# Regrouping the GpSimd-pooled scan states into pairs, with one GpSimd multiply per pair and resized rings and lags

A Trainium2 kernel in raw Bass, reviewed for correctness before it was run.

## The reference

~~~python
import numpy as np
import jax
import jax.numpy as jnp
def _softmax(x, axis=-1):
    return jax.nn.softmax(x, axis=axis)
def _gelu(x):
    return jax.nn.gelu(x, approximate=True)
def _silu(x):
    return jax.nn.silu(x)
def _sigmoid(x):
    return jax.nn.sigmoid(x)
def _layernorm(x, axis=-1, eps=1e-05):
    m = jnp.mean(x, axis=axis, keepdims=True)
    v = jnp.var(x, axis=axis, keepdims=True)
    return (x - m) / jnp.sqrt(v + eps)
def _scatter_add(tgt, idx, src, axis=0):
    return tgt.at[idx].add(src)
def _segment_sum(src, seg, n):
    return jax.ops.segment_sum(src, seg, n)
kernel_name = 'mk_prb_d1_jaxref_r4_49d362'
def setup_inputs(seed: int=0):
    np.random.seed(seed)
    _w = jnp.asarray
    def _L0_attn_setup():
        import jax, jax.numpy as jnp
        import numpy as np
        from functools import partial
        H = 512
        DI = 1024
        N = 16
        K = 4
        R = 128
        B = 2
        L = 256
        def _silu(v):
            return v * jax.nn.sigmoid(v)
        def _mamba_fwd(x, Win, Wconv, bconv, Wx, Wdt, bdt, Wout, A_log, D):
            sg = jax.lax.stop_gradient
            proj = jnp.einsum('blh,eh->bel', x, Win)
            hs, gate = (proj[:, :DI], proj[:, DI:])
            hs = jax.lax.conv_general_dilated(hs, Wconv, window_strides=(1,), padding=[(K - 1, 0)], dimension_numbers=('NCH', 'OIH', 'NCH'), feature_group_count=DI)
            hs = _silu(hs + bconv[None, :, None])
            ssm_p = jnp.einsum('bdl,pd->blp', hs, Wx)
            dt_in, Bm, Cm = (ssm_p[..., :R], ssm_p[..., R:R + N], ssm_p[..., R + N:])
            dt = jax.nn.softplus(jnp.einsum('blr,dr->bld', dt_in, Wdt) + bdt)
            dt = jnp.transpose(dt, (0, 2, 1))
            A = -jnp.exp(A_log)
            dA = jnp.exp(A[None, :, None, :] * dt[:, :, :, None])
            dBu = sg(dt[:, :, :, None] * Bm[:, None, :, :]) * hs[:, :, :, None]
            dA = sg(dA)
            Cm = sg(Cm)
            xs = (jnp.transpose(dA, (2, 0, 1, 3)), jnp.transpose(dBu, (2, 0, 1, 3)), jnp.transpose(Cm, (1, 0, 2)))
            h0 = jnp.zeros((x.shape[0], DI, N), jnp.float32)
            def step(h, inp):
                dA_t, dBu_t, C_t = inp
                h = dA_t * h + dBu_t
                y = jnp.einsum('bdn,bn->bd', h, C_t)
                return (h, y)
            _, ys = jax.lax.scan(step, h0, xs)
            y = jnp.transpose(ys, (1, 2, 0))
            y = y + hs * D[None, :, None]
            y = y * _silu(gate)
            y = y / 2.0 + sg(y / 2.0)
            return jnp.einsum('bdl,hd->blh', y, Wout)
        key = jax.random.key(seed)
        ks = jax.random.split(key, 10)
        s = 0.02
        return {'x': jax.random.normal(ks[0], (B, L, H), jnp.float32), 'Win': jax.random.normal(ks[1], (2 * DI, H), jnp.float32) * s, 'Wconv': jax.random.normal(ks[2], (DI, 1, K), jnp.float32) * 0.2, 'bconv': jax.random.normal(ks[3], (DI,), jnp.float32) * 0.1, 'Wx': jax.random.normal(ks[4], (R + 2 * N, DI), jnp.float32) * s, 'Wdt': jax.random.normal(ks[5], (DI, R), jnp.float32) * s, 'bdt': jax.random.normal(ks[6], (DI,), jnp.float32) * 0.1, 'Wout': jax.random.normal(ks[7], (H, DI), jnp.float32) * s, 'A_log': jnp.log(jnp.broadcast_to(jnp.arange(1, N + 1, dtype=jnp.float32), (DI, N))), 'D': jnp.ones((DI,), jnp.float32)}
    _L0_attn_in = _L0_attn_setup()
    def _L0_ffn_setup():
        import jax, jax.numpy as jnp
        import numpy as np
        BF16 = jnp.bfloat16
        E4M3 = jnp.float8_e4m3fn
        FEATURES = 512
        HIDDEN = 2048
        B, S = (4, 512)
        def _qdot(x, w, out_dtype=BF16):
            return jnp.dot(x.astype(E4M3), w.astype(E4M3), preferred_element_type=out_dtype)
        key = jax.random.key(seed)
        k1, k2, k3 = jax.random.split(key, 3)
        x = jax.random.normal(k1, (B, S, FEATURES), dtype=BF16)
        w_gating = jax.random.normal(k2, (2, FEATURES, HIDDEN), dtype=jnp.float32) / np.sqrt(FEATURES)
        w_linear = jax.random.normal(k3, (HIDDEN, FEATURES), dtype=jnp.float32) / np.sqrt(HIDDEN)
        return {'x': x, 'w_gating': w_gating, 'w_linear': w_linear}
    _L0_ffn_in = _L0_ffn_setup()
    _d = {'L0_attn_x': _L0_attn_in['x'], 'L0_attn_Win': _L0_attn_in['Win'], 'L0_attn_Wconv': _L0_attn_in['Wconv'], 'L0_attn_bconv': _L0_attn_in['bconv'], 'L0_attn_Wx': _L0_attn_in['Wx'], 'L0_attn_Wdt': _L0_attn_in['Wdt'], 'L0_attn_bdt': _L0_attn_in['bdt'], 'L0_attn_Wout': _L0_attn_in['Wout'], 'L0_attn_A_log': _L0_attn_in['A_log'], 'L0_attn_D': _L0_attn_in['D'], 'L0_ffn_w_gating': _L0_ffn_in['w_gating'], 'L0_ffn_w_linear': _L0_ffn_in['w_linear']}
    _x0 = _d['L0_attn_x']
    _d['L0_attn_x'] = jax.random.normal(jax.random.fold_in(jax.random.key(seed), 1), (4, 512, 512), dtype=_x0.dtype)
    del _x0
    return _d
def reference(L0_attn_x, L0_attn_Win, L0_attn_Wconv, L0_attn_bconv, L0_attn_Wx, L0_attn_Wdt, L0_attn_bdt, L0_attn_Wout, L0_attn_A_log, L0_attn_D, L0_ffn_w_gating, L0_ffn_w_linear):
    def _L0_attn_ref(x, Win, Wconv, bconv, Wx, Wdt, bdt, Wout, A_log, D):
        import jax, jax.numpy as jnp
        import numpy as np
        from functools import partial
        H = 512
        DI = 1024
        N = 16
        K = 4
        R = 128
        B = 2
        L = 256
        def _silu(v):
            return v * jax.nn.sigmoid(v)
        def _mamba_fwd(x, Win, Wconv, bconv, Wx, Wdt, bdt, Wout, A_log, D):
            sg = jax.lax.stop_gradient
            proj = jnp.einsum('blh,eh->bel', x, Win)
            hs, gate = (proj[:, :DI], proj[:, DI:])
            hs = jax.lax.conv_general_dilated(hs, Wconv, window_strides=(1,), padding=[(K - 1, 0)], dimension_numbers=('NCH', 'OIH', 'NCH'), feature_group_count=DI)
            hs = _silu(hs + bconv[None, :, None])
            ssm_p = jnp.einsum('bdl,pd->blp', hs, Wx)
            dt_in, Bm, Cm = (ssm_p[..., :R], ssm_p[..., R:R + N], ssm_p[..., R + N:])
            dt = jax.nn.softplus(jnp.einsum('blr,dr->bld', dt_in, Wdt) + bdt)
            dt = jnp.transpose(dt, (0, 2, 1))
            A = -jnp.exp(A_log)
            dA = jnp.exp(A[None, :, None, :] * dt[:, :, :, None])
            dBu = sg(dt[:, :, :, None] * Bm[:, None, :, :]) * hs[:, :, :, None]
            dA = sg(dA)
            Cm = sg(Cm)
            xs = (jnp.transpose(dA, (2, 0, 1, 3)), jnp.transpose(dBu, (2, 0, 1, 3)), jnp.transpose(Cm, (1, 0, 2)))
            h0 = jnp.zeros((x.shape[0], DI, N), jnp.float32)
            def step(h, inp):
                dA_t, dBu_t, C_t = inp
                h = dA_t * h + dBu_t
                y = jnp.einsum('bdn,bn->bd', h, C_t)
                return (h, y)
            _, ys = jax.lax.scan(step, h0, xs)
            y = jnp.transpose(ys, (1, 2, 0))
            y = y + hs * D[None, :, None]
            y = y * _silu(gate)
            y = y / 2.0 + sg(y / 2.0)
            return jnp.einsum('bdl,hd->blh', y, Wout)
        return _mamba_fwd(x, Win, Wconv, bconv, Wx, Wdt, bdt, Wout, A_log, D)
    def _L0_ffn_ref(x, w_gating, w_linear):
        import jax, jax.numpy as jnp
        import numpy as np
        BF16 = jnp.bfloat16
        E4M3 = jnp.float8_e4m3fn
        FEATURES = 512
        HIDDEN = 2048
        B, S = (4, 512)
        def _qdot(x, w, out_dtype=BF16):
            return jnp.dot(x.astype(E4M3), w.astype(E4M3), preferred_element_type=out_dtype)
        ff_gate = _qdot(x, w_gating[0])
        gate_value = jax.nn.gelu(ff_gate)
        ff1 = _qdot(x, w_gating[1])
        activations = gate_value * ff1
        outputs = _qdot(activations, w_linear)
        return outputs
    x = L0_attn_x
    xn = _layernorm(x, axis=-1)
    x = x + _L0_attn_ref(xn, L0_attn_Win, L0_attn_Wconv, L0_attn_bconv, L0_attn_Wx, L0_attn_Wdt, L0_attn_bdt, L0_attn_Wout, L0_attn_A_log, L0_attn_D) + _L0_ffn_ref(xn, L0_ffn_w_gating, L0_ffn_w_linear)
    return x
_drawn_inputs = setup_inputs
def setup_inputs(seed=0):
    import zlib
    import numpy as np
    out = dict(_drawn_inputs(seed))
    spreads = {'L0_attn_D': (1.0, 0.2)}
    factors = {}
    for name, (base, spread) in spreads.items():
        noise = np.random.default_rng([zlib.crc32(name.encode()), seed]).standard_normal(out[name].shape)
        drawn = base * np.exp(spread * noise) if base else spread * noise
        out[name] = jnp.asarray(drawn.astype(out[name].dtype))
    for name, factor in factors.items():
        out[name] = (out[name] * factor).astype(out[name].dtype)
    return out
~~~

## The kernel before

This version passed the check below.

Parts that the change does not touch are left out, as marked.

~~~python
from collections import namedtuple
from contextlib import ExitStack
import concourse.bass as bass
from concourse import mybir
F32 = mybir.dt.float32
F32R = mybir.dt.float32r
BF16 = mybir.dt.bfloat16
FP8 = mybir.dt.float8e4
U8 = mybir.dt.uint8
ALU = mybir.AluOpType
ACT = mybir.ActivationFunctionType
P = 128
B, L, H = 4, 512, 512
DI, N, TAPS, R = 1024, 16, 4, 128
HID = 2048
T = B * L
HT = H // P
LT = L // P
KU = DI // P
EPS = 1e-5
FP8_MAX = 240.0
Z_CAP = 30.0
C_TAP, C_BCONV, C_BDT, C_D, NCOL = 0, 4, 5, 6, 7
CHUNK = 2048
CHUNKS = (2 * H // P * HID + HID // P * H) // CHUNK
CHUNKS_PER_B = CHUNKS // B
NS = 2
G = N // NS
G_AHEAD = G - 2
G_PER_B = G_AHEAD // (B - 1)
SLOTS = 4
WINS = 4
DTS = 4
SWITCH, GATED, GELU, SKIP = 6, 7, 1, 12
DBUS = 8
FIVE, FOUR = (1, 4, 7, 9, 12), (1, 4, 8, 12)
POOLED = (FIVE,) * KU
POOL_LAG, PE_LAG = 3, 4
HPS, PRODS = 5, 8
EARLY = 6
class Ring:
    def __init__(self, states, size):
        self.size, self.order = size, [(k, n) for k in range(KU) for n in states[k]]
        self.total = len(self.order)
    def slot(self, k, n):
        return self.order.index((k, n)) % self.size
    def count(self, b, k, n):
        return b * self.total + self.order.index((k, n)) + 1
    def until(self, b, k, n=0):
        return b * self.total + sum(at < (k, n) for at in self.order)
    def slot_left(self, b, k, n):
        i = self.order.index((k, n))
        if i >= self.size:
            return b * self.total + i - self.size + 1 + self.total
        return b * self.total + max(j for j, at in enumerate(self.order) if j % self.size == i % self.size) + 1
OWN = tuple(tuple(n for n in range(N) if n not in POOLED[k]) for k in range(KU))
PROD, HP = Ring(OWN, PRODS), Ring(POOLED, HPS)
ADDED = [{n: [m for m in POOLED[k] if min(m + PE_LAG, N - 1) == n] for n in range(N)} for k in range(KU)]
BANKS = 2
HIDS = (3, 3, 3, 3, 4)
FFN_UNITS, MOST = len(HIDS), max(HIDS)
FFN, FFN_COPIED = (5, 5, 5, 5, 4), (10, 10, 10, 10, 8)
OUT_B, OUT_B_COPIED = (11, -3, -3, -3), {(1, 3): 0, (1, 8): 1, (2, 8): 2, (3, 8): 3}
GATE = (12, 11, 11, 11, 12, 12, 12, 3)
OUT_A_LIN = {4: (), 5: (("out_a", 0, -3), ("out_a", 1, 3), ("lin", 0, 6), ("lin", 1, 9)),
             6: (("out_a", 2, -3), ("out_a", 3, 4), ("lin", 2, 7)), 7: (("lin", 3, 6),)}
MADE = {group[:2]: k for k in OUT_A_LIN for group in OUT_A_LIN[k]}
OUT_A_COPIED = {(5, 8): 0, (5, 11): 1, (6, 8): 2, (6, 13): 3}
LIN_COPIED = {(5, 14): 0, (6, 1): 1, (6, 15): 2, (7, 14): 3}
GELU_USED, PORT_GIVEN = 4, 4
BACK = 4
MORE = {("out_a", 2): 5, ("out_a", 3): 6}
LAST = {8: ((1, 4),), 9: ((1, 5), (1, 6)), 11: ((0, 4), (0, 5)), 12: ((0, 6),), 13: ((2, 5),), 14: ((2, 6),), 15: ((3, 6),)}
StageA = namedtuple("StageA", "sync gpsimd vector scalar tensor all_stored")
StageB = namedtuple("StageB", "sync gpsimd vector scalar tensor head_start skip_term")
def build(nc, x, xT, win_hs, win_gate, wdt, wx, cols, alog, wffn, wout, outT):
    dram = [nc.dram_tensor(name, shape, dt, kind="Internal").ap() for name, shape, dt in (
        ("xnT_d", [B, P, HT * L], F32), ("xn8_d", [B, P, HT * L], U8), ("unit_d", [B * KU, P, 3 * L], F32),
        ("bc_d", [B, 2 * N, L], F32), ("w8_d", [CHUNKS, P, CHUNK], U8))]
    with ExitStack() as both:
        ident = both.enter_context(nc.sbuf_tensor("ident", [P, P], F32))
        neg_a = both.enter_context(nc.sbuf_tensor("neg_a", [P, KU, N], F32))
        skip = both.enter_context(nc.sbuf_tensor("skip", [P, KU, 1], F32))
        b_head = both.enter_context(nc.sbuf_tensor("b_head", [P, G_AHEAD * NS, L], F32))
        c_head = both.enter_context(nc.sbuf_tensor("c_head", [P, G_AHEAD * NS, L], F32))
        unit = both.enter_context(nc.sbuf_tensor("unit", [P, 2, 3, L], F32))
        b_head_loaded = both.enter_context(nc.semaphore("b_head_loaded"))
        c_loaded = [both.enter_context(nc.semaphore(f"c_loaded{g}")) for g in range(G)]
        unit_loaded = [both.enter_context(nc.semaphore(f"unit_loaded{i}")) for i in range(2)]
        ahead = b_head, c_head, unit, b_head_loaded, c_loaded, unit_loaded
        def sem(name):
            return both.enter_context(nc.semaphore(name))
        handed = namedtuple("Handed", "proj_ready conv_ready dt_ready stored")(
            sem("proj_ready"), sem("conv_ready"), sem("dt_ready"), sem("stored"))
        first = stage_a(nc, x, win_hs, wx, wdt, cols, alog, wffn, ident, neg_a, skip, ahead, dram, sem, handed)
        second = stage_b(nc, xT, win_gate, wout, outT, ident, neg_a, skip, ahead, dram, sem, handed)
        block = both.enter_context(nc.Block())
        @block.sync
        def _(sp):
            first.sync(sp)
            second.sync(sp, first.all_stored)
        @block.gpsimd
        def _(pool):
            first.gpsimd(pool, second.head_start)
            second.gpsimd(pool)
        @block.vector
        def _(dve):
            first.vector(dve)
            second.vector(dve)
        @block.scalar
        def _(act):
            first.scalar(act, second.skip_term)
            second.scalar(act)
        @block.tensor
        def _(pe):
            first.tensor(pe)
            second.tensor(pe)
def stage_a(nc, x, win_hs, wx, wdt, cols, alog, wffn, ident, neg_a, skip, ahead, dram, sem, handed):
    xnT_d, xn8_d, unit_d, bc_d, w8_d = dram
    b_head, c_head, unit, b_head_loaded, c_loaded, unit_loaded = ahead
    with ExitStack() as ctx:
        def sb(name, shape, dt=F32):
            return ctx.enter_context(nc.sbuf_tensor(name, shape, dt))
        def ps(name, shape):
            return ctx.enter_context(nc.psum_tensor(name, shape, F32))
        win_hi = sb("win_hi", [P, KU, HT * P], F32R)
        win_lo = sb("win_lo", [P, KU, HT * P], F32R)
        xnT_hi = sb("xnT_hi", [P, HT, L], F32R)
        xnT_lo = sb("xnT_lo", [P, HT, L], F32R)
        xnT = sb("xnT", [P, HT, L])
        xn8 = sb("xn8", [P, HT, L], U8)
        win_rest = sb("win_rest", [P, 2, HT * P])
        wx_hi = sb("wx_hi", [P, KU, R], F32R)
        wx_lo = sb("wx_lo", [P, KU, R], F32R)
        wbc = sb("wbc", [P, KU, 2, 2 * N], F32R)
        conv = sb("conv", [P, 2, L])
        hs_hi = sb("hs_hi", [P, 2, L], F32R)
        hs_lo = sb("hs_lo", [P, 2, L], F32R)
        x_rest = c_head
        stats = sb("stats", [P, LT, 6])
        moments = sb("moments", [P, LT, 2])
        vare, sd, rstd, newton = (sb(n, [P, LT]) for n in ("vare", "sd", "rstd", "newton"))
        cols_sb = sb("cols_sb", [P, KU, NCOL])
        unit_rows = unit[:, :, :, :].rearrange("p i w l -> p (i w) l")
        xn = unit_rows[:, 0:LT, :]
        win_sb = [unit_rows[:, LT, :], unit_rows[:, LT + 1, :], win_rest[:, 0, :], win_rest[:, 1, :]]
        wdt_sb = sb("wdt_sb", [P, DI])
        hs = sb("hs", [P, KU, L])
        dtin = sb("dtin", [P, L])
        bc = sb("bc", [2 * N, L])
        bc_low = sb("bc_low", [2 * N, L])
        soft = sb("soft", [P, 3, L])
        dt_du = sb("dt_du", [P, DTS, 2, L])
        wf = sb("wf", [P, CHUNK])
        wx_sb = wf[:, 0:KU * (R + 2 * N)].rearrange("p (k r) -> p k r", k=KU)
        w8 = sb("w8", [P, CHUNK], U8)
        tp = [ps(f"tp{i}", [P, L]) for i in range(2)]
        proj = [ps(f"proj{i}", [P, L]) for i in range(3)]
        dt_ps = ps("dt_ps", [P, L])
        bc_ps = ps("bc_ps", [P, L])
        z_bank = [ps("z_ps", [P, L]), dt_ps, bc_ps]
        ident_zero, ident_ready = sem("ident_zero"), sem("ident_ready")
        const_loaded, wdt_loaded = sem("const_loaded"), sem("wdt_loaded")
        alog_loaded, neg_a_ready = sem("alog_loaded"), sem("neg_a_ready")
        x_loaded, x_rest_loaded = sem("x_loaded"), sem("x_rest_loaded")
        var_ready, sd_ready = sem("var_ready"), sem("sd_ready")
        xn_ready, xn_used = sem("xn_ready"), sem("xn_used")
        tp_ready, xnT_ready, xnT_stored = sem("tp_ready"), sem("xnT_ready"), sem("xnT_stored")
        xn8_ready = sem("xn8_ready")
        xn8_stored = sem("xn8_stored")
        wf_loaded, w8_ready, w8_stored = sem("wf_loaded"), sem("w8_ready"), sem("w8_stored")
        win_loaded, win_split = [sem(f"win_loaded{i}") for i in range(WINS)], sem("win_split")
        win_hi_ready, wx_hi_ready, wx_split = sem("win_hi_ready"), sem("wx_hi_ready"), sem("wx_split")
        lo_ready = sem("lo_ready")
        hs_hi_ready, hs_lo_ready, ssm_summed = sem("hs_hi_ready"), sem("hs_lo_ready"), sem("ssm_summed")
        proj_ready, conv_ready, dt_ready = handed.proj_ready, handed.conv_ready, handed.dt_ready
        tap_ready, hs_ready = sem("tap_ready"), sem("hs_ready")
        hs_stored = [sem(f"hs_stored{i}") for i in range(2)]
        dtin_copied, bc_copied, bc_stored = sem("dtin_copied"), sem("bc_copied"), sem("bc_stored")
        bc_low_copied = sem("bc_low_copied")
        dt_mm, z_ready, exp_done, soft_ready = sem("dt_mm"), sem("z_ready"), sem("exp_done"), sem("soft_ready")
        du_ready = sem("du_ready")
        dt_du_stored = [sem(f"dt_du_stored{i}") for i in range(DTS)]
        dve_done = sem("dve_done")
        waited = sem("waited")
# ... lines 186 to 191 left out
        def sync_a(sp):
# ... lines 193 to 195 left out
            def load_x(b):
                tiles = x_rest[:, (b - 1) * LT:b * LT, :] if b else xn
                sp.dma_start(tiles, x[b * L:(b + 1) * L, :].rearrange("(t p) h -> p t h", p=P)
                             ).then_inc(x_rest_loaded if b else x_loaded, 16)
            def load_chunk(c):
# ... lines 201 to 274 left out
        def gpsimd_a(pool, head_start):
            nc.gpsimd.memset(ident[:, :], 0.0).then_inc(ident_zero, 1)
            pool.wait_ge(ident_zero, 1)
            nc.gpsimd.affine_select(out=ident[:, :], in_=ident[:, :], compare_op=ALU.not_equal, fill=1.0,
                                    base=0, pattern=[[-1, P]], channel_multiplier=1).then_inc(ident_ready, 1)
            for k in range(KU):
                pool.wait_ge(win_hi_ready, k + 1)
                nc.gpsimd.tensor_tensor(win_lo[:, k, :], win_sb[k % WINS], win_hi[:, k, :], ALU.subtract).then_inc(win_split, 1)
                if k == WINS:
                    pool.wait_ge(wx_hi_ready, 1)
                    nc.gpsimd.tensor_tensor(wx_lo[:, :, :], wx_sb[:, :, 0:R], wx_hi[:, :, :], ALU.subtract)
                    nc.gpsimd.tensor_tensor(wbc[:, :, 1, :], wx_sb[:, :, R:], wbc[:, :, 0, :], ALU.subtract).then_inc(wx_split, 1)
            def body(b, last):
                for k in range(KU):
                    pool.wait_ge(hs_hi_ready, b * KU + k + 1)
                    pool.wait_ge(ssm_summed, b * KU + k + 1)
                    nc.gpsimd.tensor_tensor(hs_lo[:, k % 2, :], hs[:, k, :], hs_hi[:, k % 2, :], ALU.subtract).then_inc(hs_lo_ready, 1)
                if last:
                    head_start(pool)
                for k in range(KU):
                    pool.wait_ge(dt_ready, b * KU + k + 1 + KU)
                    nc.gpsimd.tensor_tensor(dt_du[:, k % DTS, 1, :], dt_du[:, k % DTS, 0, :], hs[:, k, :], ALU.mult).then_inc(du_ready, 1)
            run_batches(pool, body)
        def vector_a(dve):
            LN_LINKS, CONV_LINKS = 7, TAPS - 2
# ... lines 300 to 313 left out
            def normalise(b, x_tile):
                dve.wait_ge(sd_ready, b + 1)
                link(nc.vector.reciprocal(rstd[:, :], sd[:, :]))
                link(nc.vector.tensor_tensor(newton[:, :], rstd[:, :], rstd[:, :], ALU.mult))
                link(nc.vector.tensor_tensor(newton[:, :], newton[:, :], vare[:, :], ALU.mult))
                link(nc.vector.tensor_scalar(newton[:, :], newton[:, :], -0.5, 1.5, ALU.mult, ALU.add))
                link(nc.vector.tensor_tensor(rstd[:, :], rstd[:, :], newton[:, :], ALU.mult))
                for t in range(LT):
                    ins = nc.vector.tensor_scalar(xn[:, t, :], x_tile(t), moments[:, t, 0:1], rstd[:, t:t + 1],
                                                  ALU.subtract, ALU.mult)
                ins.then_inc(xn_ready, 1)
            def low_tiles(b, first, last):
# ... lines 326 to 339 left out
            def convolve(b, k):
                dve.wait_ge(tap_ready, b * KU + k + 1)
                for back in range(1, TAPS):
                    ins = nc.vector.scalar_tensor_tensor(
                        out=conv[:, k % 2, back:L], in0=proj[k % 3][:, 0:L - back],
                        scalar=cols_sb[:, k, C_TAP + TAPS - 1 - back:C_TAP + TAPS - back],
                        in1=conv[:, k % 2, back:L], op0=ALU.mult, op1=ALU.add)
                    if back < TAPS - 1:
                        link(ins)
                ins.then_inc(conv_ready, 1)
            convolve(0, 0)
            dve.wait_ge(neg_a_ready, 1)
            nc.vector.tensor_scalar(neg_a[:, :, :], neg_a[:, :, :], -1.0, None, ALU.mult).then_inc(neg_a_ready, 1)
            dve.wait_ge(x_rest_loaded, 16 * (B - 1))
            def body(b, last):
# ... lines 355 to 576 left out
def stage_b(nc, xT, win_gate, wout, outT, ident, neg_a, skip, ahead, dram, sem, handed):
# ... lines 578 to 580 left out
    with ExitStack() as ctx:
        def sb(name, shape, dt=F32):
            return ctx.enter_context(nc.sbuf_tensor(name, shape, dt))
        def ps(name, shape):
            return ctx.enter_context(nc.psum_tensor(name, shape, F32))
        dbu = sb("dbu", [P, DBUS, L])
        prod = sb("prod", [P, PRODS, L])
        hp = sb("hp", [P, HPS, L])
        ident_bf = sb("ident_bf", [P, P], BF16)
        b_all = [b_head[:, g * NS:(g + 1) * NS, :] for g in range(G_AHEAD)]
        b_all += [sb(f"b_all{g}", [P, NS, L])[:, :, :] for g in range(G_AHEAD, G)]
        c_all = [c_head[:, g * NS:(g + 1) * NS, :] for g in range(G_AHEAD)]
        c_all += [sb(f"c_all{g}", [P, NS, L])[:, :, :] for g in range(G_AHEAD, G)]
        wgate = sb("wgate", [P, 2, HT * P])
        xnT = sb("xnT_b", [P, HT, L])
# ... lines 596 to 620 left out
        prod_ready, prod_used = sem("prod_ready"), sem("prod_used")
        hp_ready, hp_used = sem("hp_ready"), sem("hp_used")
        ident_bf_ready, skip_ready = sem("ident_bf_ready"), sem("skip_ready")
        y_t_ready, back_mm, y2_ready = sem("y_t_ready"), sem("back_mm"), sem("y2_ready")
# ... lines 625 to 643 left out
        def state_left(b, k, n):
            if n in POOLED[k]:
                return scanned, (b * KU + k) * N + n + 1
            return prod_ready, PROD.count(b, k, n)
# ... lines 648 to 659 left out
        def skip_term(act, b, k):
            act.wait_ge(unit_loaded[k % 2], unit_loads(b, k))
            nc.scalar.activation(unit[:, k % 2, 2, :], unit[:, k % 2, 2, :], ACT.Copy, scale=skip[:, k, 0:1]).then_inc(skip_ready, 1)
        def two_states(slot, n):
            twice = unit[:, slot, 1:2, :].broadcast_to([P, NS, L])
            return nc.gpsimd.tensor_tensor(dbu[:, n % DBUS:n % DBUS + NS, :], twice, b_all[n // NS], ALU.mult)
        def head_start(pool):
            pool.wait_ge(unit_loaded[0], unit_loads(0, 0))
# ... lines 668 to 674 left out
        def sync_b(sp, all_stored):
            def wait(semaphore, value):
                sp.wait_ge(semaphore, value)
                sp.sem_inc(waited, 1)
            def load_unit(u, slot):
                sp.dma_start(unit[:, slot, :, :].rearrange("p w l -> p (w l)"), row(unit_d, u)).then_inc(unit_loaded[slot], 16)
            def load_wgate(k):
                sp.dma_start(wgate[:, k % 2, :], win_gate[k]).then_inc(wgate_loaded[k % 2], 16)
# ... lines 683 to 686 left out
            def load_wffn(k):
                for j in range(HIDS[k]):
                    tile = sum(HIDS[:k]) + j
                    at = (k % 2 * MOST + j) * (CHUNK // 2)
                    sp.dma_start(w8_sb[:, at:at + CHUNK // 2],
                                 w8_d[tile // 2, :, tile % 2 * (CHUNK // 2):(tile % 2 + 1) * (CHUNK // 2)]).then_inc(wffn_loaded[k % 2], 16)
            def load_wlin():
                sp.dma_start(w8_sb[:, :].rearrange("p (c n) -> p c n", c=HID // P * H // CHUNK),
# ... lines 695 to 708 left out
            for g in range(G_AHEAD, G):
                load_states(0, g, b_all, 0, b_loaded)
                load_states(0, g, c_all, N, c_loaded)
            load_wgate(1)
            load_wffn(1)
# ... lines 714 to 717 left out
            def loads(b, k, opening):
# ... lines 719 to 729 left out
                    load_wffn(k + 1)
                if k == FFN_UNITS:
                    wait(ffn_mm, ffn_groups(b, k))
                    load_wlin()
                    if not last_batch:
                        load_xn8(b + 1)
                if k == KU - 1 and not last_batch:
                    for g in range(G):
                        wait(dbu_ready, u * N + (g + 1) * NS)
                        load_states(b + 1, g, b_all, 0, b_loaded)
                        wait(prod_ready, PROD.until(b, k, (g + 1) * NS))
                        wait(hp_ready, HP.until(b, k, (g + 1) * NS))
                        load_states(b + 1, g, c_all, N, c_loaded)
                        if g == 5:
                            wait(lin_mm, b * HT + HT)
                            load_wffn(0)
                            wait(gate_mm, u + 1)
                            load_xnT(b + 1)
            def outs(b, k):
                store_out(b - 1, k)
                wait(out_stored[k], b * 16)
                load_acc(b, k)
            for k in range(HT):
                loads(0, k, True)
            for b in range(B - 1):
                for k in range(HT, KU):
                    loads(b, k, False)
                for k in range(HT):
                    loads(b + 1, k, False)
                    outs(b + 1, k)
            for k in range(HT, KU):
                loads(B - 1, k, False)
            for h in range(HT):
                store_out(B - 1, h)
            for h in range(HT):
                wait(out_stored[h], 16 * B)
        def scalar_b(act):
            def sum_of(b, k):
                act.wait_ge(hp_used, HP.until(b, k + 1) + HP.total)
                nc.scalar.activation(y_t[:, :], yT[k % 2][:, :], ACT.Copy).then_inc(y_t_ready, 1)
            def body(b, k, opening):
                u = b * KU + k
                before = (k - 1) % KU
                first = opening and k == 0
                for n in range(N):
                    if n == GELU and 1 <= k <= FFN_UNITS:
                        act.wait_ge(ffn_copied, ffn_groups(b, k))
                        tiles = gate_bf[:, 0:HIDS[k - 1], :]
                        nc.scalar.activation(tiles, tiles, ACT.Gelu_apprx_tanh).then_inc(gelu_ready, 1)
                        nc.scalar.preload_act_table_set("natural_log_exp_and_others")
                    if n == SWITCH and first:
                        nc.scalar.activation(ident_bf[:, :], ident[:, :], ACT.Copy).then_inc(ident_bf_ready, 1)
                    if n == SWITCH and not first:
                        sum_of((u - 1) // KU, before)
                        act.wait_ge(gate_mm, u)
                        if not (opening and k == 1):
                            act.wait_ge(y2_ready, u - 1)
                        nc.scalar.activation(sg[:, :], mm[plan[(before, "gate", 0)][0]][:, :], ACT.Silu).then_inc(sg_ready, 1)
                        nc.scalar.preload_act_table_set("natural_log_exp_and_others")
                    if n == 0:
                        act.wait_ge(unit_loaded[k % 2], unit_loads(b, k))
                    if n == SKIP and not (b == B - 1 and k == KU - 1):
                        skip_term(act, b + (k + 1) // KU, (k + 1) % KU)
                    if n >= SLOTS:
                        act.wait_ge(*state_left(b, k, n - SLOTS))
                    elif not first:
                        act.wait_ge(*state_left((u - 1) // KU, before, n - SLOTS + N))
                    nc.scalar.activation(da[n % SLOTS][:, :], unit[:, k % 2, 0, :], ACT.Exp,
                                         scale=neg_a[:, k, n:n + 1]).then_inc(da_ready, 1)
                    if k < FFN_UNITS and 0 <= n - FFN_COPIED[k] < 2 * HIDS[k]:
                        at = n - FFN_COPIED[k]
                        if at == 0 and first:
                            act.wait_ge(handed.stored, 1)
                        if at == 0 and not first:
                            act.wait_ge(act8_ready, b * FFN_UNITS + k)
                        act.wait_ge(ffn_mm, ffn_groups(b, k) + at + 1)
                        nc.scalar.activation((gate_bf, up_bf)[at % 2][:, at // 2, :], mm[plan[(k, "ffn", at)][0]][:, :],
                                             ACT.Copy).then_inc(ffn_copied, 1)
                    if (k, n) in OUT_B_COPIED and not opening:
                        h = OUT_B_COPIED[k, n]
                        act.wait_ge(out_b_mm, b * HT + h + 1)
                        nc.scalar.activation(acc[:, h, :], mm[plan[(h, "out_b", h)][0]][:, :], ACT.Copy).then_inc(out_b_added, 1)
                    if (k, n) in OUT_A_COPIED:
                        h = OUT_A_COPIED[k, n]
                        act.wait_ge(out_a_mm, b * HT + h + 1)
                        nc.scalar.activation(acc[:, h, :], mm[plan[(MADE["out_a", h], "out_a", h)][0]][:, :], ACT.Copy).then_inc(out_a_added, 1)
                    if (k, n) in LIN_COPIED:
                        h = LIN_COPIED[k, n]
                        act.wait_ge(lin_mm, b * HT + h + 1)
                        act.wait_ge(out_b_mm, b * HT + HT)
                        nc.scalar.activation(ffn_bf[:, h, :], mm[plan[(MADE["lin", h], "lin", h)][0]][:, :], ACT.Copy).then_inc(lin_copied, 1)
            run_units(act, body)
            act.wait_ge(gate_mm, B * KU)
            act.wait_ge(y2_ready, B * KU - 1)
            nc.scalar.activation(sg[:, :], mm[plan[(KU - 1, "gate", 0)][0]][:, :], ACT.Silu).then_inc(sg_ready, 1)
            sum_of(B - 1, KU - 1)
        def gpsimd_b(pool):
            def make_dbu(b, k, n, opening):
                u = b * KU + k
                if n == 0:
                    pool.wait_ge(unit_loaded[k % 2], unit_loads(b, k))
                if k == 0 and n % NS == 0:
                    if n >= G_AHEAD * NS:
                        pool.wait_ge(b_loaded[n // NS], b * 16 + 16)
                    elif not opening:
                        pool.wait_ge(b_loaded[n // NS], b * 16)
                if not (opening and k == 0 and n < DBUS):
                    pool.wait_ge(scanned, u * N + n + NS - DBUS)
                two_states(k % 2, n).then_inc(dbu_ready, NS)
            def body(b, k, opening):
                u = b * KU + k
                for n in range(N):
                    if n % NS == 0 and not (opening and k == 0 and n < EARLY):
                        make_dbu(b, k, n, opening)
                    m = n - POOL_LAG
                    if m in POOLED[k]:
                        tile = hp[:, HP.slot(k, m), :]
                        if 1 <= k <= FFN_UNITS and m == PORT_GIVEN:
                            pool.wait_ge(act8_ready, b * FFN_UNITS + k)
                            pool.sem_inc(waited, 1)
                        pool.wait_ge(scanned, u * N + m + 1)
                        if k == 0 and (m % NS == 0 or m - 1 not in POOLED[k]):
                            pool.wait_ge(c_loaded[m // NS], b * 16 + 16)
                        nc.gpsimd.tensor_tensor(tile, tile, c_all[m // NS][:, m % NS, :], ALU.mult).then_inc(hp_ready, 1)
            run_units(pool, body)
        def vector_b(dve):
            def times_c(b, k, n):
                slot = PROD.slot(k, n)
                dve.wait_ge(scanned, (b * KU + k) * N + n + 1)
                dve.wait_ge(prod_used, PROD.slot_left(b, k, n))
                if k == 0 and (n % NS == 0 or n - 1 not in OWN[k]):
                    dve.wait_ge(c_loaded[n // NS], b * 16 + 16)
                nc.vector.tensor_tensor(prod[:, slot, :], da[n % SLOTS][:, :], c_all[n // NS][:, n % NS, :], ALU.mult).then_inc(prod_ready, 1)
            def gated(u, k):
                if u == 0:
                    dve.wait_ge(handed.stored, 1)
                dve.wait_ge(back_mm, u + 1)
                dve.wait_ge(sg_ready, u + 1)
                nc.vector.tensor_tensor(y2[:, k, :], yT[k % 2][:, :], sg[:, :], ALU.mult).then_inc(y2_ready, 1)
            def add_second_half(b, h, bank):
                dve.wait_ge(out_b_mm, b * HT + h + 1 + HT)
                dve.wait_ge(out_a_added, b * HT + h + 1)
                nc.vector.tensor_tensor(acc[:, h, :], bank[:, :], acc[:, h, :], ALU.add).then_inc(out_b_added, 1)
            def body(b, k, opening):
                u = b * KU + k
                first = opening and k == 0
                for n in range(N):
                    dve.wait_ge(da_ready, u * N + n + 1)
                    dve.wait_ge(dbu_ready, u * N + n + 1)
                    state = da[n % SLOTS][:, :]
                    if n in POOLED[k]:
                        dve.wait_ge(hp_used, HP.slot_left(b, k, n))
                        state = hp[:, HP.slot(k, n), :]
                    nc.vector.tensor_tensor_scan(state, da[n % SLOTS][:, :], dbu[:, n % DBUS, :], 0.0,
                                                 ALU.mult, ALU.add).then_inc(scanned, 1)
                    if n > 0 and n - 1 in OWN[k]:
                        times_c(b, k, n - 1)
                    elif n == 0 and k > 0:
                        times_c(b, k - 1, N - 1)
                    elif n == 0 and not opening:
                        times_c(b - 1, KU - 1, N - 1)
                    if 1 <= k <= FFN_UNITS and n == GELU_USED:
                        tiles = gate_bf[:, 0:HIDS[k - 1], :]
                        dve.wait_ge(gelu_ready, b * FFN_UNITS + k)
                        nc.vector.tensor_tensor(tiles, tiles, up_bf[:, 0:HIDS[k - 1], :], ALU.mult).then_inc(act_bf_ready, 1)
                        dve.wait_ge(act_bf_ready, b * FFN_UNITS + k)
                        dve.sem_inc(waited, 1)
                        nc.vector.tensor_scalar(act8[:, sum(HIDS[:k - 1]):sum(HIDS[:k]), :].bitcast(FP8), gate_bf[:, 0:HIDS[k - 1], :],
                                                FP8_MAX, -FP8_MAX, ALU.min, ALU.max, saturate=False).then_inc(act8_ready, 1)
                    if n == GATED and not first:
                        gated(u - 1, (k - 1) % KU)
            run_units(dve, body)
            times_c(B - 1, KU - 1, N - 1)
            gated(B * KU - 1, KU - 1)
            for h in range(HT):
                add_second_half(B - 1, h, last_banks[h])
        def tensor_b(pe):
            def back(u, k):
                pe.wait_ge(y_t_ready, u + 1)
                for t in range(LT):
                    ins = nc.tensor.transpose(yT[k % 2][:, t * P:(t + 1) * P], y_t[:, t * P:(t + 1) * P], ident[:, :])
                ins.then_inc(back_mm, 1)
            def project_out(bank, h, c, first, last=KU // 2 - 1):
                return nc.tensor.matmul(bank[:, :], wout_sb[:, c, h * P:(h + 1) * P], y2[:, c, :],
                                        start=(c == first), stop=(c == last))
            def begin_with(bank, h):
                nc.tensor.matmul(bank[:, :], ident[:, :], acc[:, h, :], start=True, stop=False)
            def add_ffn(bank, b, h):
                pe.wait_ge(ident_bf_ready, 1)
                pe.wait_ge(lin_copied, b * HT + h + 1)
                return nc.tensor.matmul(bank[:, :], ident_bf[:, :], ffn_bf[:, h, :], start=False, stop=True)
            def take_bank(b, k, group, opening):
                bank, befores = plan[(k,) + group]
                for i, ((kb, name, at), wrapped) in enumerate(befores):
                    if not (opening and (wrapped or name == "out_b")) and not (i and name == "out_b"):
                        pe.wait_ge(*bank_read(b - 1 if wrapped else b, kb, name, at))
                    if name != "out_b" and not (opening and wrapped):
                        break
                return mm[bank]
            group_bank = {}
            def beside(b, k, piece, opening):
                name, h, c = piece
                if name == "out_b" and opening:
                    return
                if name == "ffn":
                    j, s = divmod(h, 2)
                    if h == 0:
                        pe.wait_ge(wffn_loaded[k % 2], wffn_loads(b, k))
                        if k == 0:
                            pe.wait_ge(xn8_loaded, b * 16 + 16)
                    bank = take_bank(b, k, (name, h), opening)
                    pe.sem_inc(waited, 1)
                    for f in range(HT):
                        ins = nc.tensor.matmul(bank[:, :], wffn[:, k % 2, j, f, s, :].bitcast(FP8), xn8[:, f, :].bitcast(FP8),
                                               start=(f == 0), stop=(f == HT - 1))
                    ins.then_inc(ffn_mm, 1)
                    return
                if c == 0:
                    group_bank[name] = take_bank(b, k, (name, h), opening)
                bank = group_bank[name]
                if name == "gate":
                    if c == 0:
                        pe.wait_ge(wgate_loaded[k % 2], unit_loads(b, k))
                        if k == 0:
                            pe.wait_ge(xnT_loaded, b * 16 + 16)
                    ins = nc.tensor.matmul(bank[:, :], wgate[:, k % 2, c * P:(c + 1) * P], xnT[:, c, :],
                                           start=(c == 0), stop=(c == 3))
                    done = gate_mm
                elif name == "lin":
                    if c == 0:
                        pe.wait_ge(wlin_loaded, b * 16 + 16)
                        pe.wait_ge(act8_ready, b * FFN_UNITS + FFN_UNITS)
                        pe.sem_inc(waited, 1)
                    for i in range(4 * c, 4 * c + 4):
                        ins = nc.tensor.matmul(bank[:, :], wlin[:, i, h * P:(h + 1) * P].bitcast(FP8), act8[:, i, :].bitcast(FP8),
                                               start=(i == 0), stop=(i == HID // P - 1))
                    done = lin_mm
                elif name == "out_a":
                    if c == 0:
# ... lines 969 to 1008 left out
            def body(b, k, opening):
# ... lines 1010 to 1022 left out
                for n, pieces in enumerate(after):
                    if n in OWN[k]:
                        pe.wait_ge(prod_ready, PROD.count(b, k, n))
                        add_state(k, prod[:, PROD.slot(k, n), :], False).then_inc(prod_used, 1)
                    for m in ADDED[k][n]:
                        pe.wait_ge(hp_ready, HP.count(b, k, m))
                        add_state(k, hp[:, HP.slot(k, m), :], m == POOLED[k][-1]).then_inc(hp_used, 1)
                    if n == BACK and not first:
                        back(u - 1, (k - 1) % KU)
# ... lines 1032 to 1035 left out
            pe.sem_inc(prod_used, PROD.total)
            pe.sem_inc(hp_used, HP.total)
            pe.sem_inc(out_b_mm, HT)
            pe.sem_inc(out_b_added, HT)
# ... lines 1040 to 1046 left out
def kernel(L0_attn_x, L0_attn_Win, L0_attn_Wconv, L0_attn_bconv, L0_attn_Wx, L0_attn_Wdt, L0_attn_bdt,
# ... lines 1048 to 1072 left out
    args = [nc.dram_tensor(name, a.shape, mybir.dt.from_np(a.dtype), kind="ExternalInput").ap() for name, a in arrays.items()]
    outT = nc.dram_tensor("out", (H, T), F32, kind="ExternalOutput").ap()
# ... lines 1075 to 1078 left out
~~~

## The change

The change moves the states whose product with C runs on GpSimd from five scattered states per unit to neighbouring pairs: six states in five units and four in the other three. One GpSimd `tensor_tensor` over `[P, NS, L]` then multiplies both states of a pair by one group of `c_all`, so fewer instructions are dispatched. The `hp` ring grows to six slots so that a pair always lies in two adjacent slots. The lag after which TensorE adds the pooled states grows to five, and the point where GpSimd yields the shared port moves to state 3.

~~~diff
--- before.py
+++ after.py
@@ -32,12 +32,12 @@
 WINS = 4
 DTS = 4
 SWITCH, GATED, GELU, SKIP = 6, 7, 1, 12
 DBUS = 8
-FIVE, FOUR = (1, 4, 7, 9, 12), (1, 4, 8, 12)
-POOLED = (FIVE,) * KU
-POOL_LAG, PE_LAG = 3, 4
-HPS, PRODS = 5, 8
+SIX, FOUR = (2, 3, 6, 7, 10, 11), (2, 3, 10, 11)
+POOLED = (SIX, FOUR, SIX, FOUR, SIX, FOUR, SIX, SIX)
+POOL_LAG, PE_LAG = 3, 5
+HPS, PRODS = 6, 8
 EARLY = 6
 class Ring:
     def __init__(self, states, size):
         self.size, self.order = size, [(k, n) for k in range(KU) for n in states[k]]
@@ -66,9 +66,9 @@
              6: (("out_a", 2, -3), ("out_a", 3, 4), ("lin", 2, 7)), 7: (("lin", 3, 6),)}
 MADE = {group[:2]: k for k in OUT_A_LIN for group in OUT_A_LIN[k]}
 OUT_A_COPIED = {(5, 8): 0, (5, 11): 1, (6, 8): 2, (6, 13): 3}
 LIN_COPIED = {(5, 14): 0, (6, 1): 1, (6, 15): 2, (7, 14): 3}
-GELU_USED, PORT_GIVEN = 4, 4
+GELU_USED, PORT_GIVEN = 4, 3
 BACK = 4
 MORE = {("out_a", 2): 5, ("out_a", 3): 6}
 LAST = {8: ((1, 4),), 9: ((1, 5), (1, 6)), 11: ((0, 4), (0, 5)), 12: ((0, 6),), 13: ((2, 5),), 14: ((2, 6),), 15: ((3, 6),)}
 StageA = namedtuple("StageA", "sync gpsimd vector scalar tensor all_stored")
@@ -841,17 +841,18 @@
                 for n in range(N):
                     if n % NS == 0 and not (opening and k == 0 and n < EARLY):
                         make_dbu(b, k, n, opening)
                     m = n - POOL_LAG
-                    if m in POOLED[k]:
-                        tile = hp[:, HP.slot(k, m), :]
+                    if m in POOLED[k] and m % NS == NS - 1:
+                        slot = HP.slot(k, m - 1)
+                        tiles = hp[:, slot:slot + NS, :]
                         if 1 <= k <= FFN_UNITS and m == PORT_GIVEN:
                             pool.wait_ge(act8_ready, b * FFN_UNITS + k)
                             pool.sem_inc(waited, 1)
                         pool.wait_ge(scanned, u * N + m + 1)
-                        if k == 0 and (m % NS == 0 or m - 1 not in POOLED[k]):
+                        if k == 0:
                             pool.wait_ge(c_loaded[m // NS], b * 16 + 16)
-                        nc.gpsimd.tensor_tensor(tile, tile, c_all[m // NS][:, m % NS, :], ALU.mult).then_inc(hp_ready, 1)
+                        nc.gpsimd.tensor_tensor(tiles, tiles, c_all[m // NS], ALU.mult).then_inc(hp_ready, NS)
             run_units(pool, body)
         def vector_b(dve):
             def times_c(b, k, n):
                 slot = PROD.slot(k, n)
~~~

## The check

The check is the build for the chip, then a run in the instruction-level simulator with its race detector on. The run must end, and the outputs must be finite and agree with the reference within bounds. The ways it can end:

A. it passes
B. a data race: two accesses to the same memory (SBUF, PSUM or DRAM) that nothing orders, a PSUM bank conflict among them
C. a semaphore race: a wait that different increments can meet, or an increment or clear that is not ordered with a wait and can change what the wait sees
D. deadlock or hang: instructions wait on each other for ever, whether the build finds the cycle, the simulator stops, or the run times out
E. NaN or inf turns up in an output or on the way
F. wrong values: finite, but they differ from the reference by more than the check allows
G. a read of memory that was never written or still holds another tile's data, or an access out of bounds
H. the build refuses the kernel: no space, an operand or instruction that the hardware rules do not allow, or a check of the builder such as low-precision accumulation
I. the chip stops the program with an error

## The review, before the run

**Pair slots.** Pooled counts per unit are 6,4,6,4,6,4,6,6, so `HP.total` is 42, a multiple of 6. Units start at indices 0, 6, 10, 16, 20, 26, 30 and 36. Each pair therefore starts at an even index, and `slot:slot + NS` is 0:2, 2:4 or 4:6. It never wraps, and `HP.slot(k, m)` is the next slot.

**Coverage.** `m % NS == NS - 1` fires at m = 3, 7, 11 (loop n = 6, 10, 14), so no pair is lost past n = 15. `scanned >= u*N + m + 1` covers both scans. `c_all[m // NS]` is the right `[P, 2, L]` group.

**hp_ready.** It rises by 2 per pair, 42 per batch. TensorE waits for `HP.count`; an odd value is met by the pair's single increment, as with `dbu_ready`. `HP.until` at group boundaries stays even.

**hp reuse.** A DVE scan waits for the entry six earlier. That entry always lies in an earlier unit: unit 1 state 10 waits for unit 0 state 6, and unit 2 state 2 for unit 0 state 10. TensorE adds every pooled state by n = 15 of its own unit. GpSimd's in-place write is ordered before the reuse through `hp_ready` and `hp_used`.

**TensorE order.** With `PE_LAG` 5, states 2, 3, 6, 7, 10, 11 are added at n = 7, 8, 11, 12, 15, 15. State 11 comes last and carries `stop`. `sum_of` waits for `HP.until(b, k + 1) + HP.total`, which is that last add.

**prod ring.** `PROD.total` is 86, no longer a multiple of 8. `slot_left` takes the greatest j with the same residue, so index 0 of a new batch waits for index 80 (unit 7 state 8), and indices 6 and 7 wait for 78 and 79. Run-ahead at the boundary falls from 8 to 6. In batch 0 these waits are at most 86, which the initial `sem_inc` meets.

**Deadlock.** `PORT_GIVEN` 3 makes GpSimd wait for `act8_ready` at its n = 6. DVE gives it at n = 4, needing only dbu 0 to 4, already issued. TensorE's `back` at n = 4 now follows prod 4, made at DVE n = 5, which needs ACT only through n = 5. ACT's FFN copies at n = 10 to 15 (8 to 15 in unit 4) wait for matmuls at TensorE n = 4 to 9 (3 to 10 in unit 4), which need nothing later from ACT. No cycle found.

**C loads.** Group 3 (states 6, 7) is wholly pooled in unit 0 but DVE-owned in units 1, 3, 5. `times_c` waits for `c_loaded` only at k = 0, so DVE never waits directly for group 3. GpSimd does at (k 0, n 10), and its later dbu increments, which DVE awaits, carry the order. The reload waits for both `PROD.until` and `HP.until`, covering the DVE reads in unit 5.

**ACT reuse of `da`.** `state_left` follows `POOLED`; states 12 to 15 are now all owned and wait for `prod_ready`.

**Space and overlay: least trust.** `hp` grows by 2048 bytes per partition. Counting stage B with `da` in PSUM (inferred, since pooled states need an SBUF copy for GpSimd) gives about 212,256 bytes against the skill's roughly 208 KiB (212,992) usable per its SBUF page. It fits narrowly, with some allocations unseen.

Stage B also overlays stage A, so everything after `hp` shifts. The extra `hp` bytes and `ident_bf` stay within `xnT_lo`. `b_all[6]` newly reaches 256 bytes into `xnT`, and `xnT_b` reaches 256 bytes into `conv`. SP runs `second.sync` after `first.sync`. The old `b_all[7]` and `c_all[6]` already overlapped `xnT`, so its store must already be awaited. The old `xnT_b` already lay over `wx_lo` and `wbc`, which PE reads after `conv` is consumed. DVE and ACT writes further up wait for `handed.stored`. The SP waits themselves are not shown.

**Numerics.** Only the fp32 summation order changes.

A 77%, B 8%, C 1%, D 4%, E 1%, F 1%, G 1%, H 6%, I 1%

Forecast: A

## The result

The version passed the check. It also gave the right result on a Trainium2 chip.

## An earlier try

An earlier version of this change failed with a data race:

~~~text
PsumBankConflict: PSUM bank conflict (core 0): Activation READ(yT1) and the earlier PE WRITE(yT1) both use PSUM bank 5, partitions 0-31, and nothing orders them: the earlier instruction is PE instruction #836 and engine Activation is only synchronized with PE instructions through #832. Two engines may not access one 2048-byte PSUM bank within the same 32-partition quadrant at the same time, reads included and whether or not their bytes overlap (here partitions 0-127 on PE and 0-127 on Activation): the bank is one single-ported RAM per partition and the hardware does not arbitrate. On trn2 the NEFF runs to completion and NRT reports TRAINIUM_NC_ERROR_TYPE_PSUM_COLLISION (NRT_EXEC_COMPLETED_WITH_ERR, code 1004), a colliding read can return corrupted data and a colliding Activation or DVE write is mostly dropped; measured for every pairing of a PE write, an Activation read or write and a DVE read or write in one block, clean across quadrants and across banks. Order the two with a semaphore wait, or put them on different banks. (neuron-cc's scheduler fences such pairs, in a pass concourse does not run; Tile serializes the accesses to each PSUM bank.)
[cut]
~~~

From that version to this one:

~~~diff
--- before.py
+++ after.py
@@ -27,19 +27,19 @@
 NS = 2
 G = N // NS
 G_AHEAD = G - 2
 G_PER_B = G_AHEAD // (B - 1)
 SLOTS = 4
 WINS = 4
 DTS = 4
 SWITCH, GATED, GELU, SKIP = 6, 7, 1, 12
 DBUS = 8
-SIX, FOUR = (2, 3, 6, 7, 10, 11), (2, 3, 8, 9)
+SIX, FOUR = (2, 3, 6, 7, 10, 11), (2, 3, 10, 11)
 POOLED = (SIX, FOUR, SIX, FOUR, SIX, FOUR, SIX, SIX)
 POOL_LAG, PE_LAG = 3, 5
 HPS, PRODS = 6, 8
 EARLY = 6
 class Ring:
     def __init__(self, states, size):
         self.size, self.order = size, [(k, n) for k in range(KU) for n in states[k]]
         self.total = len(self.order)
     def slot(self, k, n):
~~~

## Which parts matter

Each of these was run through the same check:

- the change without its part at lines 36 to 39 (from `FIVE, FOUR = (1, 4, 7, 9, 12), (1, 4, 8, 12)`) of the kernel before: was refused by the build ("ValueError: (0, 0) is not in list /   line 855, in gpsimd_b: run_units(pool, body) /   line 652, in run_units: body(0, k, True)")
- the change without its part at lines 70 to 70 (from `GELU_USED, PORT_GIVEN = 4, 4`) of the kernel before: passed the check

## Why

**Last add of each unit.** `sum_of` lets ACT read `yT[k % 2]` after one wait: `act.wait_ge(hp_used, HP.until(b, k + 1) + HP.total)`. That counts pooled adds only. It never looks at `prod_used`, so the last pooled add must also be TensorE's last write of the sum.

`ADDED` puts state m at `min(m + PE_LAG, N - 1)`, and at each n TensorE adds the owned state first. With `SIX, FOUR = (2, 3, 6, 7, 10, 11), (2, 3, 10, 11)` and `PE_LAG` 5, states 10 and 11 both land at n = 15, after owned state 15. State 11 is therefore last in all eight units.

The earlier try decides this point. Its `FOUR` was `(2, 3, 8, 9)`, so states 8 and 9 landed at n = 13 and 14, and the add of owned state 15 followed with only `prod_used` on it. ACT could pass its wait with that write still to come. The tool reports `Activation READ(yT1)` against an earlier `PE WRITE(yT1)`, PE instruction #836, with Activation synchronized only through #832, and `yT1` belongs to odd k, where units 1, 3 and 5 use `FOUR`. The only difference to the passing version is that tuple.

The same try set the flag `m == POOLED[k][-1]` on an add that was not last. `add_state` is not printed, so what that flag does there is inferred to be the matmul's `stop`.

The rule is `POOLED[k][-1] + PE_LAG >= N - 1`. The old tuple met it with 12 + 4; the new ones meet it with 11 + 5. A lag of 3 would break it again (not run).

**Pairs.** `HP.slot(k, m - 1)` needs every odd pooled state to have its even neighbour pooled too. With the old tuples kept, `FIVE` begins with state 1, so the first lookup is for state 0 of unit 0. The build stopped with `ValueError: (0, 0) is not in list`, so the pair code cannot be built on the old tuples.

**Adjacent slots.** The units hold 6, 4, 6, 4, 6, 4, 6 and 6 pooled states. Every pair starts at an even index of 42, and with `HPS` 6 it never wraps. With five slots, a pair starting in slot 4 would have its second state in slot 0, outside `slot:slot + NS` (not run).

**Reuse of `hp`.** A scan waits for `HP.slot_left`, the add of the entry six earlier, which is always in an earlier unit. At the batch boundary 42 is a multiple of 6, so the same distance holds. `pe.sem_inc(hp_used, HP.total)` meets the waits of the first six entries of batch 0.

**Reuse of `prod`.** 86 products do not divide by 8. `slot_left` searches for the last entry with the same residue, so indices 0 to 5 of a batch wait for 80 to 85 of the one before, and indices 6 and 7 wait for 78 and 79. A plain distance of eight would make indices 0 to 5 wait for 78 to 83, which would let those products overwrite slots still in use (not run).

**`PORT_GIVEN`.** The pair code visits odd m only, so the old value 4 would never match and the `act8_ready` wait would vanish. The version with 4 passed the check, so that wait orders nothing the check needs. In the GpSimd code printed here nothing touches `act8`, so the wait appears to serve to delay GpSimd.

**Not settled.** The overlay of stage B on stage A rests partly on waits that are left out above. The passes show no race there, but not by which line. No timing is shown for `PORT_GIVEN` or for the pairs.

## On a chip

This version also gave the right result on a Trainium2 chip, so correctness is not left to the simulator alone. Nothing shown gives its speed. The Trainium skill's SBUF page says that DVE with two SBUF inputs contends with a GpSimd instruction that reads SBUF, so the cost of the longer paired multiplies and the effect of the port wait have to be timed.

## The review in hindsight

The forecast was right, and the deciding step was the paragraph on TensorE order: "State 11 comes last and carries `stop`", then that `sum_of` waits for "that last add". The earlier try failed on precisely this condition.

The step is thin in two ways. It lists the adds of `SIX` and leaves the reader to see that `FOUR` ends with the same 10 and 11. It also does not say that owned state 15 is added at n = 15 before them, although `sum_of` has no wait on `prod_used` and everything rests on that.

The review put least trust in the space and the overlay of stage B. The build accepted the space and no race appeared in the overlay. The place that a small edit is known to have broken was the choice of the last pooled state together with `PE_LAG`, where a last pooled add at n = 14 instead of n = 15 leaves ACT's read unordered with TensorE's write.

The deadlock paragraph treated the `PORT_GIVEN` wait only as a possible hazard; the run without that part shows that the check does not need it either.

## What to carry to other kernels

When one semaphore counts only some of an engine's writes to a PSUM bank, and a reader waits on it alone, check that a counted write is the last one issued. After any change of the schedule tables or lags, list the final writes for every variant of the unit, not just the longest one. When single operations become paired ones, check that each table entry has its partner and that each pair lies in adjacent ring slots without wrapping. The Trainium skill's PSUM page says a bank collision is not arbitrated by the hardware, so such an ordering must come from a wait.
